# A change to a kernel

A Trainium2 kernel in raw Bass. Each change is traced through the code before it is run; then its result is given, and at the end why.

## The inputs

From the reference program:

~~~python
kernel_name = 'mk_recurrent_d2_jaxref_r8_0c68e0'
~~~

The reference program's inputs, by name, type and shape:

~~~text
L0_attn_x: float32 [16, 256, 128]
L0_attn_W: float32 [512, 128]
L0_attn_b: float32 [512]
L0_attn_ln_w: float32 [128]
L0_attn_ln_b: float32 [128]
L0_ffn_W_in: float32 [21840, 128]
L0_ffn_b_in: float32 [21840]
L0_ffn_W_out: float32 [128, 21840]
L1_attn_Wq: float32 [128, 128]
L1_attn_Wk: float32 [128, 128]
L1_attn_Wv: float32 [128, 128]
L1_attn_conv_q: float32 [128, 4]
L1_attn_conv_k: float32 [128, 4]
L1_attn_conv_v: float32 [128, 4]
L1_attn_Wb: float32 [16, 128]
L1_attn_Wa: float32 [16, 128]
L1_attn_A_log: float32 [16]
L1_attn_dt_bias: float32 [16]
L1_attn_Wg: float32 [128, 128]
L1_attn_norm_w: float32 [8]
L1_attn_Wo: float32 [128, 128]
L1_ffn_wqkv: float32 [2, 128, 1536]
L1_ffn_q_scale: float32 [2, 64]
L1_ffn_k_scale: float32 [2, 64]
L1_ffn_wo: float32 [2, 512, 128]
L1_ffn_ln_g: float32 [2, 128]
L1_ffn_ln_b: float32 [2, 128]
L1_ffn_w1: float32 [2, 128, 682]
L1_ffn_b1: float32 [2, 682]
L1_ffn_w2: float32 [2, 341, 128]
L1_ffn_b2: float32 [2, 128]
~~~

## The kernel

This version passes the check below. Parts that the changes do not touch are left out, as marked.

~~~python
import math
from contextlib import ExitStack
import numpy as np
import concourse.bass as bass
from concourse import mybir
F32 = mybir.dt.float32
BF16 = mybir.dt.bfloat16
U32 = mybir.dt.uint32
I32 = mybir.dt.int32
ALU = mybir.AluOpType
ACT = mybir.ActivationFunctionType
AX = mybir.AxisListType
P = 128
B, T, D = 16, 256, 128
# ... lines 15 to 20 left out
TREES, FAN, DEPTH = 4, 4, 5
TOP = 4
# ... lines 23 to 32 left out
LAYERS, HEADS, DH, WIN = 2, 8, 64, 64
# ... lines 34 to 44 left out
COLS = dict(b0=0, lnw=4, lnb=5, eps6=6, eps5=7, nw=8, lng=9, lnb1=11, b1=13, b2=25)
# ... lines 46 to 82 left out
        self.sem, self.per = ctx.semaphore(name), per
    def after(self, u, k=None):
        return u * self.per + (self.per if k is None else k)
class Chain:
    def __init__(self, ctx, nc, eng, name, per):
        self.sem, self.per, self.eng, self.n = ctx.semaphore(name), per, eng, 0
# ... lines 89 to 130 left out
def layer0_phase(nc, m, scr, a):
    with Phase(nc) as ctx:
        sb = lambda n, s, d=F32: ctx.enter_context(nc.sbuf_tensor(n, s, d))
        ps = lambda n, s, d=F32: ctx.enter_context(nc.psum_tensor(n, s, d))
        st = lambda n, per=1: Step(ctx, nc, n, per)
# ... lines 136 to 164 left out
        S = ps("l0_S", [P, GT, 256])
# ... lines 166 to 197 left out
        FIRST, LAST = -10, NT + 4
        ids = lambda ap: ap.rearrange("p j d -> p (j d)")
        on = lambda h: 0 <= h < NG
# ... lines 201 to 295 left out
        def _(pe):
# ... lines 297 to 359 left out
            def weigh(h, k):
# ... lines 361 to 369 left out
                elif d == 1:
# ... lines 371 to 405 left out
            def bias():
# ... lines 407 to 427 left out
            for g in range(NG + 5):
# ... lines 429 to 454 left out
                if g == NG + 4:
                    bias()
# ... lines 457 to 516 left out
        def _(act):
# ... lines 518 to 540 left out
            def squash(h, n):
                q = (1, 3, 0, 2)[n]
                act.wait_ge(gate_full.sem, gate_full.after(h, n + 1))
                if n == 3:
                    if h >= 3:
                        act.wait_ge(raised.sem, raised.after(h - 3))
                    ins = act.activation(go[:, h % 3, :], gate_ps[:], ACT.Tanh, bias=halfb[:, 2:3], scale=0.5)
                else:
                    if n == 0 and h:
                        act.wait_ge(c_ready.sem, c_ready.after(h - 1))
                    if q == 3:
                        ins = act.activation(gz[:], gate_ps[:], ACT.Tanh, bias=m["cols"][:, COLS["b0"] + 3:COLS["b0"] + 4])
                    else:
                        ins = act.activation((gi if q else gf)[:], gate_ps[:], ACT.Tanh, bias=halfb[:, q:q + 1], scale=0.5)
                ins.then_inc(gate_kept.sem, 1)
            def gelu_top(h, k):
# ... lines 557 to 562 left out
                act.activation(AT[0:wd, slot_of(k), :], log_ps[n % 2][0:wd, :], ACT.Gelu, bias=w["top_bias"][0:wd, k:k + 1]).then_inc(log_kept.sem, 1)
            def gelu(L, r):
# ... lines 565 to 567 left out
                for k in range(PICK):
                    p, f = k // FAN, k % FAN
                    z = rows[L][:, r % SLOTS, p, (FAN + f) * D:(FAN + f + 1) * D]
                    ins = act.activation(z, z, ACT.Copy, scale=actv[L][:, r % 2, k:k + 1])
                    if k % 4 == 3:
                        ins.then_inc(scaled[L].sem, 1)
            def put_rows(r):
                hx, hc, hm = (h if on(h) else None for h in (r, r - 3, r - 4))
                act.wait_ge(scaling.sem, scaling.after(norm_rounds.index(r)))
                put = lambda out, src, k: act.activation(out, src, ACT.Identity, bias=nmr[:, k:k + 1], scale=rstd[:, k:k + 1])
# ... lines 578 to 595 left out
            def tanh_n(h):
# ... lines 597 to 599 left out
                act.activation(ids(th[:]), tp[:], ACT.Tanh, scale=m["cols"][:, COLS["lnw"]:COLS["lnw"] + 1],
                               bias=m["cols"][:, COLS["lnb"]:COLS["lnb"] + 1]).then_inc(th_ready.sem, 1)
            def tanh_f(h):
# ... lines 603 to 605 left out
                act.activation(t_[:], acc[h % 2][:], ACT.Tanh, scale=0.5).then_inc(t_ready.sem, 1)
# ... lines 607 to 669 left out
        def _(dve):
            ch = Chain(ctx, nc, dve, "l0_dve", 0)
            four = lambda ap: ap.rearrange("p (a f) -> p a f", f=FAN)
            def dots(L, r):
# ... lines 674 to 678 left out
                for k in range(PICK):
                    row = rows[L][:, s, k // FAN, :]
                    z, bias = row[:, k % FAN * D:(k % FAN + 1) * D], row[:, 2 * FAN * D + k % FAN:2 * FAN * D + k % FAN + 1]
                    ins = dve.tensor_tensor_reduce(z, z, x, 1.0, bias, ALU.mult, ALU.add, accum_out=pick[L][:, r % 2, k:k + 1])
# ... lines 683 to 830 left out
def prepare_phase(nc, m, scr, a):
    with Phase(nc) as ctx:
        sb = lambda n, s, d=F32: ctx.enter_context(nc.sbuf_tensor("pr_" + n, s, d))
        ps = lambda n: ctx.enter_context(nc.psum_tensor("pr_" + n, [P, GW], F32))
        st = lambda n, per=1: Step(ctx, nc, "pr_" + n, per)
# ... lines 836 to 850 left out
        bank = [ps(f"ps{k}") for k in range(3)]
# ... lines 852 to 950 left out
        def _(act):
# ... lines 952 to 964 left out
            def roots(n):
                act.preload_act_table_set("natural_log_exp_and_others")
                act.wait_ge(ss_ready.sem, ss_ready.after(n))
                act.activation(lss[:], ss[:], ACT.Ln, bias=m["cols"][:, COLS["eps6"]:COLS["eps6"] + 1]).then_inc(logged.sem, 1)
# ... lines 969 to 971 left out
                act.activation(rt_ps[:, 0, :], lss[:, 0, :], ACT.Exp, scale=-0.5)
                act.activation(rt_ps[:, 1, :], lss[:, 1, :], ACT.Exp, scale=-0.5, bias=lnhd[:]).then_inc(rooted.sem, 1)
# ... lines 974 to 997 left out
            act.activation(soft[:, 0], zz[:, 0], ACT.Abs, bias=m["dt_compact"][:, 0:1])
            act.activation(soft[:, 1], zz[:, 1], ACT.Abs).then_inc(abs_ready.sem, 1)
            act.wait_ge(abs_ready.sem, 1)
            act.activation(soft, soft, ACT.Exp, scale=-1.0).then_inc(e_ready.sem, 1)
            act.wait_ge(e_ready.sem, 1)
            act.wait_ge(lnhd_set.sem, 1)
            act.activation(u, soft[:, 0], ACT.Ln, bias=one_[:, 1:2])
            act.activation(soft[:, 1], soft[:, 1], ACT.Ln, bias=one_[:, 0:1]).then_inc(log_ready.sem, 1)
            act.wait_ge(log_ready.sem, 1)
            act.activation(u, u, ACT.Exp, scale=-1.0).then_inc(part_ready.sem, 1)
# ... lines 1008 to 1011 left out
            act.activation(al[:], zz[:, 0], ACT.Exp, scale=neg[:, 1:2]).then_inc(al_ready.sem, 1)
            act.activation(be[:], zz[:, 1], ACT.Exp, scale=-1.0).then_inc(be_ready.sem, 1)
# ... lines 1014 to 1075 left out
        def _(dve):
            ch = Chain(ctx, nc, dve, "pr_dve", 0)
            link = ch.link
            def sums(n):
# ... lines 1080 to 1098 left out
            sums(0)
# ... lines 1100 to 1108 left out
            for n, (c, g) in enumerate(groups):
# ... lines 1110 to 1140 left out
                if n + 1 < N:
                    sums(n + 1)
# ... lines 1143 to 1159 left out
def local_phase(nc, m, scr, out):
    U = LAYERS * B
    with Phase(nc) as ctx:
        sb = lambda n, s, d=F32: ctx.enter_context(nc.sbuf_tensor("lo_" + n, s, d))
        ps = lambda n: ctx.enter_context(nc.psum_tensor("lo_" + n, [P, 512], F32))
        st = lambda n, per=1: Step(ctx, nc, "lo_" + n, per)
        NP = HEADS // 2
# ... lines 1167 to 1170 left out
        rn = sb("rn", [P, 2, 2, 2 * HEADS])
        c1, c2 = sb("c1", [P, 2, 2 * INNER]), sb("c2", [P, 2 * INNER])
        V, VE = sb("V", [P, 3, 2, INNER]), sb("VE", [P, 2, INNER])
        qT, kT = m["qT"], m["kT"]
        n1, n2 = 4 * NP * P, 2 * NP * T
        prob, pT = (m["shared"][:, z:z + n1].rearrange("p (j e k t) -> p j e k t", j=2, e=2, k=NP) for z in (0, n1))
        oT = m["shared"][:, 2 * n1:2 * n1 + n2].rearrange("p (v k t) -> p v k t", v=2, k=NP)
        yT = m["shared"][:, 2 * n1 + n2:2 * n1 + n2 + B * T].rearrange("p (u t) -> p u t", u=B)
        nmx, sums, rsum = sb("nmx", [P, 2, 2, NP]), sb("sums", [P, 2, 2 * NP]), sb("rsum", [P, 2, 2 * NP])
        y1s = [sb("y1", [P, T + 1]), m["pre"][:, 0:T + 1]]
        sqx, lnv, rstd, hn = sb("sqx", [P, T]), sb("lnv", [P, T]), sb("rstd", [P, T]), sb("hn", [P, T])
        n3 = 2 * n1 + n2 + B * T
        gg = m["shared"][:, n3:n3 + 3 * T].rearrange("p (k t) -> p k t", k=3)
        y2 = sb("y2", [P, T])
        NR = CB // 2
        ops, qo = m["de_ops"], m["de_qo"]
        S = sb("de_S", [P, NR, 2 * HD * HD])
        kS, outer = sb("de_kS", [P, 3, 2, HD, HD]), sb("de_outer", [P, 2, 2, HD, HD])
        part = sb("de_part", [P, 2 * HD * HD])
        pred, dv = sb("de_pred", [P, 32]), sb("de_dv", [P, 32])
        qS, o_, osq = sb("de_qS", [P, 2 * HB * 2 * HD * HD]), sb("de_o", [P, 2, HB, 2, 2 * HD]), sb("de_osq", [P, HB, 2, 2 * HD])
        oss, olog, orms = sb("de_oss", [P, 4 * HB]), sb("de_olog", [P, 4 * HB]), sb("de_orms", [P, 4 * HB])
        turned = sb("de_turned", [P, 2, 2, HD, CB])
        qk_ps = ctx.enter_context(nc.psum_tensor("lo_qk_ps", [P, 2, INNER], F32))
        q_ps, k_ps = qk_ps[:, 0, :], qk_ps[:, 1, :]
        v_ps, ft_ps, o_ps, h_ps = (ps(n) for n in ("v_ps", "ft_ps", "o_ps", "h_ps"))
        s_ps = ctx.enter_context(nc.psum_tensor("lo_s_ps", [P, 2, NP * P], F32))
        consts = st("consts")
        hT_in, VE_in = m["hT_in"], [st(f"VE_in{z}", 32) for z in (0, 1)]
        qk_full, v_full, sq_ready, v_kept, parts = st("qk_full", 2), st("v_full", 2), st("sq_ready", 2), st("v_kept", 2), st("rot_parts", 2)
        rn_ready, rot_ready = st("rn_ready"), st("rot_ready", 2)
        f2_full, q_kept, k_kept = st("qk_turned", 4), st("q_kept", 2), st("k_kept", 2)
        crossed, rotated = st("qk_crossed", 2), st("qk_rotated", 2)
        s_full, mx_ready, prob_ready, pn_ready = st("s_full", 2), st("mx_ready", 2), st("prob_ready", 4), st("pn_ready", 4)
        pt_full, pt_kept, pv_full, o_kept = st("pt_full", 4), st("pt_kept", 4), st("pv_full", 2), st("o_kept", 2)
        wo_full, y1_ready, xc_full, sqx_ready = st("wo_full"), st("y1_ready"), st("xc_full"), st("sqx_ready")
        var_full, rstd_ready, hn_ready = st("var_full"), st("rstd_ready"), st("hn_ready")
        g_full, gg_ready, u_ready, w2_full, y2_ready = st("g_full", 3), st("gg_ready", 3), st("u_ready", 3), st("w2_full"), st("y2_ready")
        t_full, t_kept = st("t_full"), st("t_kept")
        ops_in, qo_in, o_stored = m["ops_in"], m["qo_in"], [st(f"de_o_stored{z}", 32) for z in (0, 1)]
        ctx.used.append(m["gate_stored"].sem)
        ctx.used += [s.sem for n in ("hT_in", "ops_in", "qo_in", "ops_stored") for s in m[n]]
        S_ready, qS_read, o_ready, oss_ready, orms_ready, o_normed = (st("de_" + k) for k in ("S_ready", "qS_read", "o_ready", "oss_ready", "orms_ready", "o_normed"))
        olog_ready, o_summed = st("de_olog_ready"), st("de_o_summed")
# ... lines 1215 to 1220 stand in the diff
        y1_of = lambda w: y1s[w == LAST]
        ft_of = lambda x: s_ps[:, 1, 0:T] if x == LAST - 1 else ft_ps[:, 0:T]
        MIX = [(0, 0), (0, 1), (0, 2), (0, 3), (1, 0), (1, 1), (1, 3), (1, 2)]
        line = lambda ap, pat: ap.rearrange(f"{pat} -> p ({pat[2:]})")
        sq_l, c1_l, qT_l, kT_l = line(sq[:], "p a x"), line(c1[:], "p a x"), line(qT, "p a k t"), line(kT, "p a k t")
        part_at = lambda ap, q: ap[:, q * GW:(q + 1) * GW]
        u_buf = lambda n: part_at(c1_l, MIX[n][1]) if MIX[n][0] else yT[:, 2 * MIX[n][1]:2 * MIX[n][1] + 2, :].rearrange("p u t -> p (u t)")
        g_buf = lambda n: part_at(qT_l if MIX[n][0] else sq_l, MIX[n][1])
        x_buf = lambda n: part_at(c2[:], MIX[n][0]) if MIX[n][1] == 3 else part_at(kT_l, MIX[n][1]) if MIX[n][0] else yT[:, B // 2 + 2 * n:B // 2 + 2 * n + 2, :].rearrange("p u t -> p (u t)")
        mix_ps = [v_ps[:], v_ps[:], o_ps[:], q_ps, o_ps[:], h_ps[:], k_ps, o_ps[:]]
        tiles = lambda n: slice(8 * MIX[n][1] + MIX[n][0], 8 * MIX[n][1] + 8, 2)
        by_tile = lambda ap: ap.rearrange("p (s d) -> p s d", d=D)
        y_last, x_last = (z.rearrange("p (h s d) -> p h s d", h=2, d=D) for z in (sq_l[:, 0:2 * GW], c2[:]))
        sl_last = m["xn_tok"][:, NT - 8:NT, :].rearrange("p (s h) d -> p h s d", h=2)
        parts_in, x_in = [st(f"attn_parts_in{n}", 32) for n in range(8)], [st(f"x_in{n}", 16) for n in range(8)]
        blended, mixed, copied, product, silued = (st(k) for k in ("blended", "mixed", "copied", "product", "silued"))
        y_ready, ends, y_stored = st("y_ready"), st("last_product"), st("y_stored", 16)
        last_ready = st("last_ready")
        block = ctx.block()
        col = lambda k, i=0: m["cols"][:, COLS[k] + i:COLS[k] + i + 1]
        yin = lambda u: m["xT_pad"][:, u, TAPS - 1:] if u < B else yT[:, u - B, :]
        on = lambda u: 0 <= u < U
        @block.sync
        def _(sp):
            def load(c):
                at = c * CB // CT
                sp.wait_ge(m["ops_stored"][at % 2].sem, m["ops_stored"][at % 2].after(at // 2))
                sp.wait_ge(S_ready.sem, S_ready.after(NR * (c - 1) - 1))
                sp.wait_ge(o_ready.sem, o_ready.after(2 * (c - 2) + 1))
                load_chunk(sp, m, scr, c)
            def shift(u):
                if u >= B:
                    sp.wait_ge(y2_ready.sem, y2_ready.after(u - B))
                if u >= 2:
                    sp.wait_ge(v_full.sem, v_full.after(u - 2))
                    sp.wait_ge(qk_full.sem, qk_full.after(u - 2))
                src = yin(u)
                sp.dma_start(hT[0:64, u % 2, :], src[0:64, :]).then_inc(hT_in[u % 2].sem, 16)
                sp.dma_start(hT[64:P, u % 2, 1:T], src[64:P, 0:T - 1]).then_inc(hT_in[u % 2].sem, 16)
            def split_v(u):
                sp.wait_ge(v_kept.sem, v_kept.after(u))
                if u >= 2:
                    sp.wait_ge(pv_full.sem, pv_full.after(u - 2))
                sp.dma_start(VE[0:64, u % 2, :], V[0:64, u % 3, 1, :]).then_inc(VE_in[u % 2].sem, 16)
# ... lines 1265 to 1326 left out
        def _(pe):
# ... lines 1328 to 1346 left out
            def turn_qk(v, i, w):
# ... lines 1348 to 1357 left out
                elif dst is ft_ps:
# ... lines 1359 to 1362 left out
                elif v:
                    pe.wait_ge(o_kept.sem, o_kept.after(v - 1, 1))
                for k in range(NP):
# ... lines 1366 to 1368 left out
            def scores(v, j):
# ... lines 1370 to 1376 left out
                elif 2 * v + j:
                    pe.wait_ge(pn_ready.sem, 2 * (2 * v + j))
# ... lines 1379 to 1383 left out
                for k in range(NP):
                    for w in (0, 1):
                        for e in (0, 1):
# ... lines 1387 to 1391 left out
                            elif j:
# ... lines 1393 to 1397 left out
            def turn_prob(v, j, e):
                pe.wait_ge(pn_ready.sem, pn_ready.after(v, 2 * j + e + 1))
# ... lines 1400 to 1403 left out
                        pe.wait_ge(t_kept.sem, t_kept.after(v - 2 - B))
                elif (j, e) == (0, 1):
                    pe.wait_ge(pt_kept.sem, pt_kept.after(v, 1))
                elif v == LAST:
                    pass
                elif e == 0:
                    if v:
                        pe.wait_ge(y2_ready.sem, y2_ready.after(v - 1))
                else:
                    pe.wait_ge(q_kept.sem, q_kept.after(v + 1))
                for k in range(NP):
                    ins = pe.transpose(dst[:, k * P:(k + 1) * P], prob[:, j, e, k, :], m["ident"][:])
                ins.then_inc(pt_full.sem, 1)
            def weigh(v, j):
                par = v % 2
                pe.wait_ge(pt_kept.sem, pt_kept.after(v, 2 * j + 2))
                pe.wait_ge(v_kept.sem, v_kept.after(v))
                if j:
                    pe.wait_ge(VE_in[par].sem, VE_in[par].after(v // 2))
                if 2 * v + j:
                    pe.wait_ge(o_kept.sem, 2 * v + j)
                for k in range(NP):
                    for e in (0, 1):
                        hd = slice((2 * k + e) * DH, (2 * k + e + 1) * DH)
                        if j == 0:
                            ins = pe.matmul(o_ps[64 * e:64 * e + 64, k * P:(k + 1) * P], V[:, v % 3, 0, hd], pT[:, 0, e, k, :], start=True, stop=True)
                        else:
                            for w, src in ((0, VE[:, par, hd]), (1, V[:, v % 3, 1, hd])):
                                ins = pe.matmul(o_ps[64 * e:64 * e + 64, k * P + w * WIN:k * P + (w + 1) * WIN], src,
                                                pT[:, 1, e, k, w * WIN:(w + 1) * WIN], start=True, stop=True)
                ins.then_inc(pv_full.sem, 1)
            def out_proj(w):
                pe.wait_ge(o_kept.sem, o_kept.after(w))
                pe.wait_ge(pt_kept.sem, pt_kept.after(w, 3))
                if 0 < w < LAST:
                    pe.wait_ge(y2_ready.sem, y2_ready.after(w - 1))
                for k in range(NP):
                    ins = pe.matmul(h_of(w)[:, 0:T], m["wo"][:, w // B, k, :], oT[:, w % 2, k, :], start=(k == 0), stop=(k == NP - 1))
                ins.then_inc(wo_full.sem, 1)
            def center(w):
                if w == 0:
                    pe.wait_ge(consts.sem, 1)
                pe.wait_ge(y1_ready.sem, y1_ready.after(w))
                pe.matmul(h_of(w)[:, 0:T], m["center"][:, 0, :], y1_of(w)[:, 1:T + 1], start=True, stop=False)
# ... lines 1448 to 1453 stand in the diff
                if k == 0:
                    pe.wait_ge(hn_ready.sem, hn_ready.after(w))
                elif k == 1:
                    last = min(w + 2, U - 1)
                    pe.wait_ge(v_kept.sem, v_kept.after(last))
                    if w:
                        pe.wait_ge(u_ready.sem, u_ready.after(w - 1, 2))
                    if w == LAST - 1:
                        pe.wait_ge(copied.sem, copied.after(1))
                else:
                    if w < LAST:
                        pe.wait_ge(pt_kept.sem, pt_kept.after(w + 1, 2))
                    else:
                        pe.wait_ge(u_ready.sem, u_ready.after(w - 1))
                dst = (h_of(w), v_ps, ft_ps)[k]
                for side in (0, 1):
                    ins = pe.matmul(dst[0:n, side * T:(side + 1) * T], m["w1"][:, w // B, side * HID + at:side * HID + at + n], hn[:], start=True, stop=True)
                ins.then_inc(g_full.sem, 1)
            def contract(x):
                pe.wait_ge(u_ready.sem, u_ready.after(x))
                for k, (at, n) in enumerate(HCH):
                    ins = pe.matmul(h_of(x)[:, 0:T], m["w2"][0:n, x // B, k, :], gg[0:n, k, :], start=(k == 0), stop=(k == 2))
                ins.then_inc(w2_full.sem, 1)
            def turn_out(x):
                pe.wait_ge(y2_ready.sem, y2_ready.after(x))
                if x + 2 < U:
                    pe.wait_ge(k_kept.sem, k_kept.after(x + 2))
                elif x < LAST:
                    pe.wait_ge(pt_kept.sem, pt_kept.after(LAST))
                else:
                    pe.wait_ge(u_ready.sem, u_ready.after(LAST))
                for i in (0, 1):
                    ins = pe.transpose(ft_of(x)[:, i * P:(i + 1) * P], y2[:, i * P:(i + 1) * P], m["ident"][:])
                ins.then_inc(t_full.sem, 1)
            def mix(n):
                pe.wait_ge(blended.sem, blended.after(n))
                if n == 0:
                    pe.wait_ge(u_ready.sem, u_ready.after(LAST - 2))
                elif n == 1:
                    pe.wait_ge(copied.sem, copied.after(0))
                elif n == 2:
                    pe.wait_ge(o_kept.sem, o_kept.after(LAST))
                elif n == 4:
                    pe.wait_ge(copied.sem, copied.after(2))
                elif n == 5:
                    pe.wait_ge(y2_ready.sem, y2_ready.after(LAST - 1))
                elif n == 7:
                    pe.wait_ge(product.sem, product.after(0))
                else:
                    pe.wait_ge(pn_ready.sem, pn_ready.after(LAST))
# ... lines 1504 to 1577 left out
            turn_prob(LAST, 1, 1)
            hidden(LAST - 1, 0)
            weigh(LAST, 1)
            hidden(LAST - 1, 1)
            hidden(LAST - 1, 2)
            out_proj(LAST)
            mix(2)
            contract(LAST - 1)
            center(LAST)
            mix(3)
            variance(LAST)
            turn_out(LAST - 1)
            mix(4)
            hidden(LAST, 0)
            hidden(LAST, 1)
            hidden(LAST, 2)
            mix(5)
            contract(LAST)
            mix(6)
            turn_out(LAST)
            mix(7)
        @block.scalar
        def _(act):
            ch = Chain(ctx, nc, act, "lo_act", 1)
            def squares(u, i):
                n = 2 * u + i
                act.wait_ge(qk_full.sem, n + 1)
                if n >= 2:
                    act.wait_ge(parts.sem, n - 1)
                act.activation(sq[:, i, :], flat(qk_of(u, i)[:]), ACT.Square).then_inc(sq_ready.sem, 1)
            def keep_v(u, i):
                n = 2 * u + i
                act.wait_ge(v_full.sem, n + 1)
                if u >= 3:
                    act.wait_ge(pv_full.sem, pv_full.after(u - 3))
                    act.wait_ge(VE_in[(u - 3) % 2].sem, VE_in[(u - 3) % 2].after((u - 3) // 2))
                act.copy(V[:, u % 3, i, :], v_ps[:]).then_inc(v_kept.sem, 1)
            def exps(v, j):
                act.wait_ge(rn_ready.sem, rn_ready.after(v))
                for e in (0, 1):
                    act.wait_ge(mx_ready.sem, mx_ready.after(v, j + 1))
                    if v:
                        act.wait_ge(pn_ready.sem, pn_ready.after(v - 1, 2 * j + e + 1))
# ... lines 1621 to 1627 stand in the diff
                if v:
                    act.wait_ge(pv_full.sem, pv_full.after(v - 1, j + 1))
                act.copy(flat(pT[:, j, e, :, :]), prob_bank(v, 2 * j + e)).then_inc(pt_kept.sem, 1)
            def keep_o(v, j):
                act.wait_ge(pv_full.sem, pv_full.after(v, j + 1))
                if v >= 2:
                    act.wait_ge(wo_full.sem, wo_full.after(v - 2))
                act.copy(oT[:, v % 2, :, j * P:(j + 1) * P], o_ps[:].rearrange("p (k t) -> p k t", t=P)).then_inc(o_kept.sem, 1)
            def square_c(w):
                act.wait_ge(xc_full.sem, xc_full.after(w))
                if w:
                    act.wait_ge(var_full.sem, var_full.after(w - 1))
                act.activation(sqx[:], h_of(w)[:, 0:T], ACT.Square).then_inc(sqx_ready.sem, 1)
            def root(w):
                ch.begin(w)
                act.wait_ge(var_full.sem, var_full.after(w))
                ch.link(act.activation(lnv[:], h_of(w)[:, T:2 * T], ACT.Ln, bias=col("eps5")))
                if w:
                    act.wait_ge(hn_ready.sem, hn_ready.after(w - 1))
                act.activation(rstd[:], lnv[:], ACT.Exp, scale=-0.5).then_inc(rstd_ready.sem, 1)
                ch.end()
            def keep_k(v, i):
                act.wait_ge(f2_full.sem, f2_full.after(v, 2 * i + 2))
                if v >= 2:
                    act.wait_ge(s_full.sem, s_full.after(v - 2))
                act.copy(kT[:, v % 2, :, i * P:(i + 1) * P], qk_bank(2 * i + 1)[:].rearrange("p (k t) -> p k t", t=P)).then_inc(k_kept.sem, 1)
            def keep_q(v, i):
                act.wait_ge(f2_full.sem, f2_full.after(v, 2 * i + 1))
                if (v, i) == (0, 0):
                    act.wait_ge(m["gate_stored"].sem, m["gate_stored"].after(NG - 1))
                if v >= 2:
                    act.wait_ge(s_full.sem, s_full.after(v - 2))
                act.copy(qT[:, v % 2, :, i * P:(i + 1) * P], qk_bank(2 * i)[:].rearrange("p (k t) -> p k t", t=P)).then_inc(q_kept.sem, 1)
            def norm_roots(u):
                act.wait_ge(ss_floored.sem, ss_floored.after(u))
                act.activation(lns[:], ssf[:], ACT.Ln).then_inc(ss_logged.sem, 1)
                act.wait_ge(ss_logged.sem, ss_logged.after(u))
                if u >= 2:
                    act.wait_ge(rot_ready.sem, rot_ready.after(u - 2))
                act.activation(rn[:, u % 2, :, :].rearrange("p a h -> p (a h)"), lns[:], ACT.Exp, scale=-0.5).then_inc(rn_ready.sem, 1)
            def gelu(w, k):
                at, n = HCH[k]
                act.wait_ge(g_full.sem, g_full.after(w, k + 1))
                if w:
                    act.wait_ge(w2_full.sem, w2_full.after(w - 1))
                src = (h_of(w), v_ps, ft_ps)[k]
                c = 6 * (w // B) + 3 + k
                act.activation(gg[0:n, k, :], src[0:n, T:2 * T], ACT.Gelu, bias=m["b1"][0:n, c:c + 1]).then_inc(gg_ready.sem, 1)
            def o_roots(h):
                act.wait_ge(oss_ready.sem, oss_ready.after(h))
                if h:
                    act.wait_ge(o_normed.sem, o_normed.after(h - 1))
                act.activation(olog[:], oss[:], ACT.Ln, scale=1.0 / HD, bias=col("eps5")).then_inc(olog_ready.sem, 1)
                act.wait_ge(olog_ready.sem, olog_ready.after(h))
                act.activation(orms[:], olog[:], ACT.Exp, scale=-0.5).then_inc(orms_ready.sem, 1)
            def keep_out(x):
                act.wait_ge(t_full.sem, t_full.after(x - B))
                act.copy(sized(m["xn_tok"][:, (x - B) * 2:(x - B) * 2 + 2, :]), ft_ps[:, 0:T]).then_inc(t_kept.sem, 1)
            def silu_quad(a):
                act.wait_ge(t_kept.sem, t_kept.after(4 * a + 3))
                z = sized(m["xn_tok"][:, 8 * a:8 * a + 8, :])
                act.activation(z, z, ACT.Silu).then_inc(silued.sem, 1)
            def silu_kept():
                act.wait_ge(t_kept.sem, t_kept.after(LAST - 2 - B))
                z = sized(m["xn_tok"][:, NT - 8:NT - 4, :])
                act.activation(z, z, ACT.Silu).then_inc(silued.sem, 1)
            def silu_out(x):
                act.wait_ge(t_full.sem, t_full.after(x - B))
                act.activation(sized(m["xn_tok"][:, (x - B) * 2:(x - B) * 2 + 2, :]), ft_of(x), ACT.Silu).then_inc(silued.sem, 1)
            for t in range(U):
                act.preload_act_table_set("natural_log_exp_and_others")
                if on(t - 2):
# ... lines 1700 to 1709 stand in the diff
                if on(t):
                    keep_v(t, 0)
                if on(t - 2):
                    keep_pT(t - 2, 1, 0)
                    keep_pT(t - 2, 1, 1)
                if on(t - 1):
                    keep_k(t - 1, 1)
                if on(t - 2):
                    keep_o(t - 2, 1)
                if on(t - 1):
                    exps(t - 1, 0)
                if on(t - 3) and t - 3 >= B:
                    keep_out(t - 3)
                if on(t):
                    squares(t, 1)
                    keep_v(t, 1)
                if on(t - 2):
                    square_c(t - 2)
                if on(t - 1):
                    keep_pT(t - 1, 0, 0)
                if on(t - 2):
                    root(t - 2)
                    o_roots(t - 2)
                if on(t):
                    norm_roots(t)
                if on(t - 1):
                    keep_pT(t - 1, 0, 1)
                if on(t - 2):
                    gelu(t - 2, 0)
                    gelu(t - 2, 1)
                    gelu(t - 2, 2)
            act.preload_act_table_set("natural_log_exp_and_others")
            exps(LAST - 1, 1)
            keep_q(LAST, 0)
            keep_o(LAST - 1, 0)
            keep_k(LAST, 0)
            o_roots(LAST - 1)
            keep_q(LAST, 1)
            keep_pT(LAST - 1, 1, 0)
            keep_pT(LAST - 1, 1, 1)
            keep_k(LAST, 1)
            keep_o(LAST - 1, 1)
            exps(LAST, 0)
            keep_out(LAST - 2)
# ... lines 1754 to 1759 left out
            keep_o(LAST, 0)
            keep_pT(LAST, 1, 0)
            keep_pT(LAST, 1, 1)
            keep_o(LAST, 1)
# ... lines 1764 to 1779 left out
        def _(pool):
# ... lines 1781 to 1787 left out
            def recur(n):
                p, r = n // NR % 2, n % NR
                if r == 0:
                    pool.wait_ge(ops_in[p].sem, ops_in[p].after(n // NR // 2))
                now, new = S[:, n % NR], S[:, (n + 1) % NR]
                both = now.rearrange("p (g v k) -> p g v k", g=2, k=HD).unsqueeze(1).broadcast_to([P, 3, 2, HD, HD])
                link(pool.tensor_tensor(kS[:], both, by_key(n, U0, 3), ALU.mult))
                z = kS[:, 0:2].rearrange("p i g v k -> p (i g v) k")
                link(pool.tensor_tensor(z[:, :, 0:4], z[:, :, 0:4], z[:, :, 4:8], ALU.add))
                link(pool.tensor_tensor(z[:, :, 0:2], z[:, :, 0:2], z[:, :, 2:4], ALU.add))
                link(pool.tensor_tensor(pred[:], z[:, :, 0], z[:, :, 1], ALU.add))
                link(pool.tensor_tensor(dv[:], ops[:, p, r, W0:W0 + 32], pred[:], ALU.subtract))
                link(pool.tensor_tensor(outer[:], dv[:].rearrange("p (i g v) -> p i g v", g=2, v=HD).unsqueeze(4).broadcast_to([P, 2, 2, HD, HD]), by_key(n, K0, 2), ALU.mult))
                z = outer[:].rearrange("p i g v k -> p i (g v k)")
                link(pool.tensor_tensor(part[:], z[:, 0], z[:, 1], ALU.add))
                if n >= NR - 1:
                    pool.wait_ge(qS_read.sem, qS_read.after((n + 1 - NR) // HB))
                pool.tensor_tensor(new, part[:], kS[:, 2].rearrange("p g v k -> p (g v k)"), ALU.add).then_inc(S_ready.sem, 1)
                pool.wait_ge(S_ready.sem, S_ready.after(n))
            def scale_k(u, i):
                pool.wait_ge(parts.sem, parts.after(u, i + 1))
                pool.wait_ge(rn_ready.sem, rn_ready.after(u))
                z = c1[:, i, INNER:].rearrange("p (h j) -> p h j", j=DH)
                pool.tensor_tensor(z, z, rn[:, u % 2, i, HEADS:].unsqueeze(2).broadcast_to([P, HEADS, DH]), ALU.mult).then_inc(rot_ready.sem, 1)
                pool.wait_ge(rot_ready.sem, rot_ready.after(u, i + 1))
            for t in range(U + 0):
                if on(t):
                    recur(HB * t + 0)
                    recur(HB * t + 1)
                    scale_k(t, 0)
                    recur(HB * t + 2)
                    recur(HB * t + 3)
                    scale_k(t, 1)
            for k, n in enumerate((0, 1, 4, 5, 2)):
                y = by_tile(u_buf(n))
                if MIX[n][0]:
                    pool.wait_ge(product.sem, product.after(n - 4))
                else:
                    pool.wait_ge(copied.sem, copied.after(n))
                    pool.wait_ge(silued.sem, silued.after(n))
                    link(pool.tensor_tensor(y, y, m["xn_tok"][:, tiles(n), :], ALU.mult))
                pool.wait_ge(x_in[n].sem, 16)
                pool.tensor_tensor(y, y, by_tile(x_buf(n)), ALU.add).then_inc(y_ready.sem, 1)
# ... lines 1831 to 1837 stand in the diff
                dve.wait_ge(qo_in[p].sem, qo_in[p].after(h // 4))
                dve.wait_ge(S_ready.sem, S_ready.after(HB * h + HB - 2))
                states = S[:, n0:n0 + HB].unsqueeze(2).broadcast_to([P, HB, 2, 2 * HD * HD])
                q = qo[:, p, 0, n0:n0 + HB].rearrange("p n i (g k) -> p (n i g) k", k=HD).unsqueeze(2).broadcast_to([P, 4 * HB, HD, HD])
                dve.tensor_tensor(qS[:].rearrange("p (a v k) -> p a v k", v=HD, k=HD), states, q, ALU.mult).then_inc(qS_read.sem, 1)
                dve.wait_ge(qS_read.sem, qS_read.after(h))
            def answer(h, part):
                p, n0 = h // 2 % 2, HB * (h % 2)
                o = o_[:, h % 2]
                if part == 0:
                    dve.tensor_reduce(o.rearrange("p n i x -> p (n i x)"), qS[:].rearrange("p (a k) -> p a k", k=HD), AX.X, ALU.add).then_inc(o_summed.sem, 1)
                    return
                dve.wait_ge(o_summed.sem, o_summed.after(h))
                dve.tensor_tensor(o, o, qo[:, p, 1, n0:n0 + HB], ALU.add).then_inc(o_ready.sem, 1)
                dve.wait_ge(o_ready.sem, o_ready.after(h))
                chd.link(dve.tensor_tensor(osq[:], o, o, ALU.mult))
                if h:
                    dve.wait_ge(orms_ready.sem, orms_ready.after(h - 1))
                dve.tensor_reduce(oss[:], osq[:].rearrange("p n i (g v) -> p (n i g) v", v=HD), AX.X, ALU.add).then_inc(oss_ready.sem, 1)
            def o_normalise(h):
                c = h // 2
                dve.wait_ge(orms_ready.sem, orms_ready.after(h))
                if c >= 2:
                    dve.wait_ge(o_stored[c % 2].sem, o_stored[c % 2].after(c // 2 - 1))
                at = 2 * HB * (h % 2)
                dst = turned[:, c % 2, :, :, at:at + 2 * HB].rearrange("p g v t -> p t g v")
                r = orms[:].rearrange("p (t g) -> p t g", g=2).unsqueeze(3).broadcast_to([P, 2 * HB, 2, HD])
                dve.tensor_tensor(dst, o_[:, h % 2].rearrange("p n i (g v) -> p (n i) g v", v=HD), r, ALU.mult).then_inc(o_normed.sem, 1)
            def sums_of(u, i):
                n = 2 * u + i
                dve.wait_ge(sq_ready.sem, n + 1)
                if i == 0 and u:
                    dve.wait_ge(ss_floored.sem, ss_floored.after(u - 1))
                ins = dve.tensor_reduce(ss[:, i, :], sq[:, i, :].rearrange("p (h j) -> p h j", j=DH), AX.X, ALU.add)
                if i:
                    ins.then_inc(ss_summed.sem, 1)
                    dve.wait_ge(ss_summed.sem, ss_summed.after(u))
            def floors(u):
                if u:
                    dve.wait_ge(ss_logged.sem, ss_logged.after(u - 1))
                dve.tensor_scalar(ssf[:], ss[:].rearrange("p a h -> p (a h)"), 1e-24, None, ALU.max).then_inc(ss_floored.sem, 1)
            H2 = DH // 2
            heads_of = lambda u, i: qk_of(u, i)[:].rearrange("p a (h j) -> p a h j", j=DH)
            turned_heads = c2[:].rearrange("p (a h j) -> p a h j", a=2, j=DH)
            rot = lambda u, i, c, j0, j1: m["tab"][:, u // B, :, c, i, j0:j1].unsqueeze(2).broadcast_to([P, 2, HEADS, j1 - j0])
            def cross(u, i):
                n, heads = 2 * u + i, heads_of(u, i)
                dve.wait_ge(sq_ready.sem, n + 1)
                if n:
                    dve.wait_ge(parts.sem, n)
                dve.tensor_tensor(turned_heads[:, :, :, 0:H2], heads[:, :, :, H2:DH], rot(u, i, 1, 0, H2), ALU.mult)
                dve.tensor_tensor(turned_heads[:, :, :, H2:DH], heads[:, :, :, 0:H2], rot(u, i, 1, H2, DH), ALU.mult).then_inc(crossed.sem, 1)
            def along(u, i):
                dve.wait_ge(crossed.sem, crossed.after(u, i + 1))
                dve.tensor_tensor(heads_of(u, i), heads_of(u, i), rot(u, i, 0, 0, DH), ALU.mult).then_inc(rotated.sem, 1)
            def add_parts(u, i):
                dve.wait_ge(rotated.sem, rotated.after(u, i + 1))
                if u:
                    dve.wait_ge(f2_full.sem, f2_full.after(u - 1, 2 * i + 2))
                dve.tensor_tensor(c1[:, i, :], flat(qk_of(u, i)[:]), c2[:], ALU.add).then_inc(parts.sem, 1)
            def maxima(v, j):
                dve.wait_ge(s_full.sem, s_full.after(v, j + 1))
                dve.wait_ge(rn_ready.sem, rn_ready.after(v))
                if v:
                    dve.wait_ge(prob_ready.sem, prob_ready.after(v - 1, 2 * j + 2))
                chm.link(dve.tensor_reduce(flat(nmx[:, j]), s_of(v, j)[:].rearrange("p e (k t) -> p (e k) t", t=P), AX.X, ALU.max, negate=True))
                dve.tensor_tensor(nmx[:, j], nmx[:, j], rn[:, v % 2, j, 0:HEADS].rearrange("p (k e) -> p e k", e=2), ALU.mult).then_inc(mx_ready.sem, 1)
            def normalise(v, j):
                if v == 0 and j == 0:
                    for k in (0, 1):
# ... lines 1908 to 1918 stand in the diff
                    dve.tensor_tensor(prob[:, j, e], z, rsum[:, j, at].unsqueeze(2).broadcast_to([P, NP, P]), ALU.mult).then_inc(pn_ready.sem, 1)
            def residual(w):
                dve.wait_ge(wo_full.sem, wo_full.after(w))
                dve.tensor_tensor(y1_of(w)[:, 1:T + 1], yin(w), h_of(w)[:, 0:T], ALU.add).then_inc(y1_ready.sem, 1)
            def normed(w):
                dve.wait_ge(rstd_ready.sem, rstd_ready.after(w))
                if w:
                    dve.wait_ge(g_full.sem, g_full.after(w - 1))
                dve.scalar_tensor_tensor(hn[:], h_of(w)[:, 0:T], col("lng", w // B), rstd[:], ALU.mult, ALU.mult).then_inc(hn_ready.sem, 1)
            def gate(w, k):
                at, n = HCH[k]
                dve.wait_ge(gg_ready.sem, gg_ready.after(w, k + 1))
                src = (h_of(w), v_ps, ft_ps)[k]
                c = 6 * (w // B) + k
                dve.scalar_tensor_tensor(gg[0:n, k, :], src[0:n, 0:T], m["b1"][0:n, c:c + 1], gg[0:n, k, :], ALU.add, ALU.mult).then_inc(u_ready.sem, 1)
            def output(x):
                dve.wait_ge(w2_full.sem, w2_full.after(x))
                if x > B:
                    dve.wait_ge(t_full.sem, t_full.after(x - 1 - B))
                dst = yT[:, x, :] if x < B else y2[:]
                dve.scalar_tensor_tensor(dst, h_of(x)[:, 0:T], col("b2", x // B), y1_of(x)[:, 1:T + 1], ALU.add, ALU.add).then_inc(y2_ready.sem, 1)
            def blend(n):
                dve.wait_ge(parts_in[n].sem, 32)
                dve.scalar_tensor_tensor(u_buf(n), u_buf(n), col("nw"), g_buf(n), ALU.mult, ALU.mult).then_inc(blended.sem, 1)
            def copy_mix(n):
                dve.wait_ge(mixed.sem, mixed.after(n))
                dve.tensor_copy(u_buf(n), mix_ps[n]).then_inc(copied.sem, 1)
            def multiply(n):
                dve.wait_ge(mixed.sem, mixed.after(n))
                dve.wait_ge(silued.sem, silued.after(MIX[n][1]))
                dve.tensor_tensor(by_tile(u_buf(n)), by_tile(mix_ps[n]), m["xn_tok"][:, tiles(n), :], ALU.mult).then_inc(product.sem, 1)
            def add_x(n):
                dve.wait_ge(product.sem, product.after(2))
                dve.wait_ge(x_in[n].sem, 16)
                dve.tensor_tensor(u_buf(n), u_buf(n), x_buf(n), ALU.add).then_inc(last_ready.sem, 1)
            def multiply_last(s0, s1, k):
                dve.wait_ge(mixed.sem, mixed.after(6))
                dve.wait_ge(silued.sem, silued.after(k))
                z = qk_ps[:].rearrange("p h (s d) -> p h s d", d=D)
                dve.tensor_tensor(y_last[:, :, s0:s1, :], z[:, :, s0:s1, :], sl_last[:, :, s0:s1, :], ALU.mult).then_inc(ends.sem, 1)
            def add_last(s0, s1, k):
                dve.wait_ge(ends.sem, k)
                for n in (3, 6):
                    dve.wait_ge(x_in[n].sem, 16)
# ... lines 1963 to 2066 left out
def lay_out(v):
# ... lines 2068 to 2074 left out
    at = [(FAN ** d - 1) // (FAN - 1) for d in range(DEPTH + 2)]
# ... lines 2076 to 2086 left out
    bias = np.concatenate([lv(b_in, d).reshape(-1) for d in range(TOP)])[place]
# ... lines 2088 to 2090 left out
    for k in range(12):
# ... lines 2092 to 2096 left out
        a["top_bias"][:z.stop - z.start, k] = bias[z]
# ... lines 2098 to 2133 left out
    scale = base[None] ** ((t - T // 2) / f(WIN // 2))[:, None]
    scale = np.concatenate([scale, scale], axis=-1)
    sign = np.concatenate([-np.ones(DH // 2, f), np.ones(DH // 2, f)])
    cos, sin = np.cos(freq), np.sin(freq) * sign
    rot = np.stack([np.stack([8 * cos * scale, 8 * sin * scale]), np.stack([cos / scale, sin / scale])])
# ... lines 2139 to 2171 left out
def program(nc, a, out):
    tok = lambda ap: ap.rearrange("(n p) d -> p n d", p=P)
    with ExitStack() as keep:
        res = lambda k, s: keep.enter_context(nc.sbuf_tensor(k, s, F32))
        m = {k: res(k, s) for k, s in dict(cols=[P, NCOL], ident=[P, P], xn_tok=[P, NT, D], xT_pad=[P, B, PADT], pre=[P, PRE]).items()}
        at = 0
# ... lines 2178 to 2182 left out
        at = 0
        for k, s in WIDE.items():
# ... lines 2185 to 2188 left out
            elif len(s) == 4:
# ... lines 2190 to 2213 left out
~~~

## The check

Each version is built for the chip and then run in the instruction-level simulator with its race detector on. The run must end, and the outputs must be finite and agree with the reference within bounds. A version can fail by a data race, a semaphore race, a deadlock, NaN or inf, wrong values, a read of memory that it has not written, or a refusal by the build. The simulator fills memory that was never written with NaN and refuses most reads of bytes that still belong to an earlier tile.

## Change 1, to the kernel above

~~~diff
--- before.py
+++ after.py
@@ -1215,6 +1215,7 @@
         LAST = U - 1
         qk_of = lambda u, i: s_ps if (u, i) == (0, 1) else qk_ps
         qk_bank = lambda k: o_ps if k == 2 else ft_ps
+        sum_at = lambda v, j: sums[:, j, :] if v == LAST else h_ps[:, T + 2 * NP * j:T + 2 * NP * (j + 1)]
         prob_bank = lambda v, k: s_ps[:, k - 2, :] if v == LAST and k >= 2 else (ft_ps, ft_ps, h_ps, o_ps)[k][:]
         s_of = lambda v, j: qk_ps if (v, j) == (LAST, 1) else s_ps
         h_of = lambda w: s_ps[:, 0, :] if w == LAST else h_ps[:]
@@ -1448,6 +1449,8 @@
                 pe.matmul(h_of(w)[:, 0:T], m["center"][:, 1, :], y1_of(w)[:, 0:T], start=False, stop=True).then_inc(xc_full.sem, 1)
             def variance(w):
                 pe.wait_ge(sqx_ready.sem, sqx_ready.after(w))
+                if w < LAST - 1:
+                    pe.wait_ge(pn_ready.sem, pn_ready.after(w + 1, 2))
                 pe.matmul(h_of(w)[:, T:2 * T], m["mean_mat"][:], sqx[:], start=True, stop=True).then_inc(var_full.sem, 1)
             def hidden(w, k):
                 at, n = HCH[k]
@@ -1621,7 +1624,7 @@
                     for k in range(NP):
                         here = s_of(v, j)[:, e, k * P:(k + 1) * P]
                         ins = act.activation(here, here, ACT.Exp,
-                                             scale=rn[:, v % 2, j, 2 * k + e:2 * k + e + 1], bias=nmx[:, j, e, k:k + 1], accum_out=sums[:, j, e * NP + k:e * NP + k + 1])
+                                             scale=rn[:, v % 2, j, 2 * k + e:2 * k + e + 1], bias=nmx[:, j, e, k:k + 1], accum_out=sum_at(v, j)[:, e * NP + k:e * NP + k + 1])
                     ins.then_inc(prob_ready.sem, 1)
             def keep_pT(v, j, e):
                 act.wait_ge(pt_full.sem, pt_full.after(v, 2 * j + e + 1))
@@ -1700,10 +1703,10 @@
                     exps(t - 2, 1)
                 if on(t - 1):
                     keep_q(t - 1, 0)
+                if on(t - 2):
+                    keep_o(t - 2, 0)
                 if on(t):
                     squares(t, 0)
-                if on(t - 2):
-                    keep_o(t - 2, 0)
                 if on(t - 1):
                     keep_k(t - 1, 0)
                     keep_q(t - 1, 1)
@@ -1831,7 +1834,7 @@
         @block.vector
         def _(dve):
             ss_summed = st("ss_summed")
-            rsum_ready = st("rsum_ready", 4)
+            rsum_ready = st("rsum_ready", 3)
             chd, chm = Chain(ctx, nc, dve, "de_dve", 0), Chain(ctx, nc, dve, "lo_dve_max", 0)
             def query(h):
                 p, n0 = h // 2 % 2, HB * (h % 2)
@@ -1908,11 +1911,18 @@
                         dve.wait_ge(m["ops_stored"][k].sem, m["ops_stored"][k].after(T // CT // 2 - 1))
                 for e in (0, 1):
                     at, n = slice(e * NP, (e + 1) * NP), 2 * j + e + 1
-                    if v:
-                        dve.wait_ge(pn_ready.sem, pn_ready.after(v - 1, n))
-                    dve.wait_ge(prob_ready.sem, prob_ready.after(v, n))
-                    dve.reciprocal(rsum[:, j, at], sums[:, j, at]).then_inc(rsum_ready.sem, 1)
-                    dve.wait_ge(rsum_ready.sem, rsum_ready.after(v, n))
+                    if j == 0:
+                        if v:
+                            dve.wait_ge(pn_ready.sem, pn_ready.after(v - 1, n))
+                        dve.wait_ge(prob_ready.sem, prob_ready.after(v, n))
+                        dve.reciprocal(rsum[:, 0, at], sum_at(v, 0)[:, at]).then_inc(rsum_ready.sem, 1)
+                        dve.wait_ge(rsum_ready.sem, rsum_ready.after(v, n))
+                    elif e == 0:
+                        if v:
+                            dve.wait_ge(pn_ready.sem, pn_ready.after(v - 1, 4))
+                        dve.wait_ge(prob_ready.sem, prob_ready.after(v, 4))
+                        dve.reciprocal(rsum[:, 1, :], sum_at(v, 1)).then_inc(rsum_ready.sem, 1)
+                        dve.wait_ge(rsum_ready.sem, rsum_ready.after(v, 3))
                     if v:
                         dve.wait_ge(pt_full.sem, pt_full.after(v - 1, n))
                     z = s_of(v, j)[:, e, :].rearrange("p (k t) -> p k t", t=P)
~~~

### Trace

1. Hunks in order.
 - `sum_at` places the row sums for v < LAST in `h_ps` columns T+8j to T+8j+8. With T=256 and NP=4 that is 256..263 for j=0 and 264..271 for j=1. v=LAST keeps SBUF `sums`.
 - `variance(w)` gains a wait on `pn_ready.after(w + 1, 2)` for w < LAST-1.
 - `exps` sends `accum_out` to `sum_at`.
 - In the ACT loop `keep_o(t - 2, 0)` moves ahead of `squares(t, 0)`.
 - `rsum_ready` goes from 4 to 3 per unit.
 - `normalise` keeps two reciprocals for j=0 and does one of eight columns for j=1.

2. Operands. `h_ps` is [P, 512] F32, 2048 bytes per partition, one bank. The last column used is 271, so nothing is out of bounds. ACT writes fp32 to PSUM and DVE reads one PSUM tensor in the reciprocal; both are legal by the Trainium skill's PSUM page. U = 32 and LAST = 31, so v=31 uses SBUF on both the write and the read side. Names match.

3. `rsum_ready` counts. Unit 0: j=0, e=0 gives 1, awaited `after(0,1)`=1. e=1 gives 2, awaited 2. j=1 gives 3, awaited `after(0,3)`=3. Unit 1 continues at 4, 5, 6, awaited 3+1, 3+2, 3+3. Unit 31 ends at 96. Every wait equals the count of increments issued so far. For j=1, e=1 the removed `prob_ready` wait is covered by `prob_ready.after(v, 4)` at e=0, and the removed `pn_ready` wait by `pn_ready.after(v - 1, 4)`.

4. Are sums j=1 overwritten before they are read? `turn_prob(v, 1, 0)` fills all of `h_ps` through `prob_bank`. It waits `pn_ready.after(v, 3)`, which the DVE raises after the single reciprocal has read all eight j=1 columns. Separate reciprocals would have lost the e=1 half; the merge prevents that.

5. Are sums j=0 overwritten? Take unit 5. On ACT in trip t=6, `exps(5, 0)` follows `keep_pT(4, 1, 0)`, which consumed the previous `h_ps` contents. `out_proj(4)` and `center(4)` write columns 0..255 only. `variance(4)` writes 256..511 and now waits `pn_ready.after(5, 2)` = 22, reached only after both j=0 reciprocals have read. Bytes are preserved. At w=29 the wait is `after(30, 2)` and still present. At w=30 it is absent, but unit 31's sums lie in SBUF.

6. Earlier writers of those bytes. `exps(5, 1)` opens trip 7, after `gelu(4, 0)` read columns 256..511 on the same queue, having waited `g_full`. So `hidden(4, 0)` is complete. No byte overlap is found here.

7. Does the new wait deadlock? In a trip, ACT issues `exps(t-1, 0)`, `square_c(t-2)`, `keep_pT(t-1, 0, 0)`, `root(t-2)`. `keep_pT` needs `pt_full`, hence `pn_ready.after(t-1, 1)`, before `root` can feed `normed(t-2)`. Since that order worked, the DVE calls `normalise(t-1, 0)` ahead of `normed(t-2)`, and e=1 lies in the same call. Its `prob_ready` comes from `exps` ahead of `square_c`. No cycle shows; the PE and DVE main loops are left out, so this is not fully proved.

8. The moved `keep_o(t-2, 0)` waits `pv_full`, from `weigh(t-2, 0)`, and `wo_full.after(t-4)`. `weigh` waits `pt_kept.after(v, 2)`, raised in the previous trip, and an earlier `o_kept`. Nothing in its printed body needs `squares(t, 0)`. The PE order that would settle this is left out.

9. Next, the bank instead of the bytes. The Trainium skill's PSUM page says two engines on one bank and quadrant at once collide even at disjoint columns, reads included. All accesses here cover overlapping quadrants of the single `h_ps` bank. Is `exps(5, 0)` ordered with `out_proj(4)`? `out_proj(4)` waits `o_kept.after(4)` and `pt_kept.after(4, 3)`. ACT raises the last of these in `keep_o(4, 1)`, and the next ACT call is `exps(5, 0)`, which waits on `rn_ready`, `mx_ready` and `pn_ready.after(4, ...)`. None of these names `wo_full`, and `out_proj` names no `prob_ready`. The PE may therefore write columns 0..255 while ACT writes 256..263.

10. Could queue order close it? If PE issued `out_proj(4)` before `scores(5, 0)`, the matmuls finish in order, and `s_full` to `mx_ready` would order that pair. That leaves `residual(4)`, a DVE read of columns 0..255, and `center(4)`, which waits only `y1_ready`. Unless PE issued `center(4)` too before `scores(5, 0)`, for it to avoid `exps(5, 0)` and the reciprocals, `residual(4)` would have to follow all of `normalise(5, 0)` on DVE or PE would need another wait. In the former case the newly added `variance` wait would be superfluous. Its presence suggests otherwise, though the left-out order decides.

11. The same question for `exps(5, 1)`. It starts right after `gelu(4, 2)` on ACT. `contract(4)` waits `u_ready.after(4)` and writes `h_ps[:, 0:T]`; `output(4)` then reads it on DVE. The waits in `exps` are `rn_ready`, `mx_ready` and the previous unit's `pn_ready`; none names `w2_full` or `y2_ready`. `turn_prob(5, 1, 0)` has `y2_ready.after(v - 1)`, but that comes after the exponentials. A DVE order placing `maxima(5, 1)` after `output(4)` would separate them, but no printed line does so.

12. Previously `exps` touched `s_ps` or `qk_ps` banks and SBUF, so `h_ps` had one owner at a time: `gate` follows `gg_ready`, `normed` follows `rstd_ready`, `center` follows `y1_ready`. The new accumulators add a second user, and the only added wait, in `variance`, protects bytes 256 onward, not the bank.

13. Weighing. Values, counts and byte lifetimes close. The finding is possible simultaneous access to the `h_ps` bank by ACT accumulator writes against `out_proj`, `center` or `contract`, and DVE reciprocals against `center`. The left-out queue orders might separate them, so the forecast is uncertain, but printed waits do not: a PSUM bank conflict is the likeliest first failure.

Verdict before the run: it fails with a data race (chance of passing: 42 in 100).

### Result

The version failed with a data race.

~~~text
PsumBankConflict: PSUM bank conflict (core 0): DVE READ(lo_h_ps) and the earlier Activation WRITE(lo_h_ps) both use PSUM bank 5, partitions 0-31, and nothing orders them: the earlier instruction is Activation instruction #1491 and engine DVE is only synchronized with Activation instructions through #1487.
Prior Instruction I-15632 : ACT Activation out=[dt.float32@lo_s_ps_set+896:[[1024, 128], [1, 128]], dt.float32@lo_h_ps_set+263:[[512, 128], [1, 1]]] in=[dt.float32@lo_s_ps_set+896:[[1024, 128], [1, 128]], dt.float32@lo_nmx_set+7:[[16, 128], [1, 1]], dt.float32@lo_rn_set+7:[[64, 128], [1, 1]], 0] func=ActivationFunctionType.Exp  update:S[lo_prob_ready]++1
Current Instruction I-21249 : DVE Reciprocal wait:S[lo_prob_ready]>=1 out=[dt.float32@lo_rsum_set:[[16, 128], [1, 4]]] in=[dt.float32@lo_h_ps_set+256:[[512, 128], [1, 4]]]  update:S[lo_rsum_ready]++1
~~~

## Trying a fix

In unit 0, DVE `reciprocal` for j=0, e=0 reads `h_ps` columns 256..259 after `prob_ready` >= 1, which covers Activation only through #1487. Activation #1491 is the last e=1 exponential (k=3) of the same `exps(0, 0)`; its `accum_out` writes column 263 of PSUM bank 5. Moving the sums into PSUM set this off: one call's halves share a bank. One reciprocal per j, after both halves, closes it. The sums also need a bank nobody else uses meanwhile. `h_ps` is not one, by steps 9 to 11 of the trace. `o_ps` is one for j=0: ACT runs `keep_o(v - 1, 1)` before `exps(v, 0)`, and `weigh(v, 0)` waits for `pt_kept.after(v, 2)`. For j=1 no printed bank is free, so those sums return to SBUF, and the `variance` wait guards nothing.

~~~diff
--- before.py
+++ after.py
@@ -1216,5 +1216,5 @@
         qk_of = lambda u, i: s_ps if (u, i) == (0, 1) else qk_ps
         qk_bank = lambda k: o_ps if k == 2 else ft_ps
-        sum_at = lambda v, j: sums[:, j, :] if v == LAST else h_ps[:, T + 2 * NP * j:T + 2 * NP * (j + 1)]
+        sum_at = lambda v, j: sums[:, j, :] if j or v == LAST else o_ps[:, 0:2 * NP]
         prob_bank = lambda v, k: s_ps[:, k - 2, :] if v == LAST and k >= 2 else (ft_ps, ft_ps, h_ps, o_ps)[k][:]
         s_of = lambda v, j: qk_ps if (v, j) == (LAST, 1) else s_ps
@@ -1450,6 +1450,4 @@
             def variance(w):
                 pe.wait_ge(sqx_ready.sem, sqx_ready.after(w))
-                if w < LAST - 1:
-                    pe.wait_ge(pn_ready.sem, pn_ready.after(w + 1, 2))
                 pe.matmul(h_of(w)[:, T:2 * T], m["mean_mat"][:], sqx[:], start=True, stop=True).then_inc(var_full.sem, 1)
             def hidden(w, k):
@@ -1835,5 +1833,5 @@
         def _(dve):
             ss_summed = st("ss_summed")
-            rsum_ready = st("rsum_ready", 3)
+            rsum_ready = st("rsum_ready", 2)
             chd, chm = Chain(ctx, nc, dve, "de_dve", 0), Chain(ctx, nc, dve, "lo_dve_max", 0)
             def query(h):
@@ -1912,16 +1910,10 @@
                 for e in (0, 1):
                     at, n = slice(e * NP, (e + 1) * NP), 2 * j + e + 1
-                    if j == 0:
+                    if e == 0:
                         if v:
-                            dve.wait_ge(pn_ready.sem, pn_ready.after(v - 1, n))
-                        dve.wait_ge(prob_ready.sem, prob_ready.after(v, n))
-                        dve.reciprocal(rsum[:, 0, at], sum_at(v, 0)[:, at]).then_inc(rsum_ready.sem, 1)
-                        dve.wait_ge(rsum_ready.sem, rsum_ready.after(v, n))
-                    elif e == 0:
-                        if v:
-                            dve.wait_ge(pn_ready.sem, pn_ready.after(v - 1, 4))
-                        dve.wait_ge(prob_ready.sem, prob_ready.after(v, 4))
-                        dve.reciprocal(rsum[:, 1, :], sum_at(v, 1)).then_inc(rsum_ready.sem, 1)
-                        dve.wait_ge(rsum_ready.sem, rsum_ready.after(v, 3))
+                            dve.wait_ge(pn_ready.sem, pn_ready.after(v - 1, 2 * j + 2))
+                        dve.wait_ge(prob_ready.sem, prob_ready.after(v, 2 * j + 2))
+                        dve.reciprocal(rsum[:, j, :], sum_at(v, j)).then_inc(rsum_ready.sem, 1)
+                        dve.wait_ge(rsum_ready.sem, rsum_ready.after(v, j + 1))
                     if v:
                         dve.wait_ge(pt_full.sem, pt_full.after(v - 1, n))
~~~

Each reciprocal now follows all eight exponentials of its j, and `rsum_ready` counts two per unit, awaited as `after(v, j + 1)`. The eight `o_ps` columns are read before `pn_ready` lets `turn_prob` and then `weigh(v, 0)` proceed. The next `turn_qk` into `o_ps` likely waits for `o_kept.after(v - 1, 1)`. What remains is a left-out branch of `turn_qk`, or the moved `keep_o(t - 2, 0)` meeting a PE order that needs `squares(t, 0)` first. Passing looks likely. Chance of passing: 82 in 100.

The patched version failed with a data race.

~~~text
RaceCondition: Single-core race (core 0)
WRITE(lo_o_ps) without proper synchronization with prior op READ(lo_o_ps) which is Activation instruction #1481, but this WRITE is only synchronized with Activation instructions through #1480.
Prior Instruction I-15587 : ACT TensorCopy wait:S[lo_qk_turned]>=3 out=[dt.float32@wide_set+6996:[[12336, 128], [256, 4], [1, 128]]] in=[dt.float32@lo_o_ps_set:[[512, 128], [1, 512]]]  update:S[lo_q_kept]++1
Current Instruction I-15594 : ACT Activation wait:S[lo_mx_ready]>=1 out=[dt.float32@lo_s_ps_set:[[1024, 128], [1, 128]], dt.float32@lo_o_ps_set:[[512, 128], [1, 1]]] in=[dt.float32@lo_s_ps_set:[[1024, 128], [1, 128]], dt.float32@lo_nmx_set:[[16, 128], [1, 1]], dt.float32@lo_rn_set:[[64, 128], [1, 1]], 0] func=ActivationFunctionType.Exp 
~~~

### A second try, on top of the first

The first fault is gone: its cause held, but the first patch fell short by relying on Activation queue order. The message names two Activation instructions. #1481 is the `q_kept` copy `keep_q(0, 1)`, which reads all of `o_ps`. The current write is the first exponential of `exps(0, 0)`, whose `accum_out` goes to column 0 of `o_ps`, while it is synchronized only through #1480. Queue order does not wait for that read to finish. For v >= 1 the same gap lies after `keep_o(v - 1, 1)`, the last reader before `exps(v, 0)`. The repair must wait for these readers: `q_kept.after(0)`, which is 2, for unit 0, and `o_kept.after(v - 1)`, which is 2v, afterwards. Unit LAST keeps SBUF and needs neither.

~~~diff
--- before.py
+++ after.py
@@ -1616,4 +1616,8 @@
             def exps(v, j):
                 act.wait_ge(rn_ready.sem, rn_ready.after(v))
+                if j == 0 and v == 0:
+                    act.wait_ge(q_kept.sem, q_kept.after(0))
+                elif j == 0 and v < LAST:
+                    act.wait_ge(o_kept.sem, o_kept.after(v - 1))
                 for e in (0, 1):
                     act.wait_ge(mx_ready.sem, mx_ready.after(v, j + 1))
~~~

Both awaited counts come from copies issued earlier in the same ACT queue, so the waits cannot deadlock by themselves, and no later increment can precede them. They cover all earlier ACT reads of `o_ps`, including `keep_pT(v - 1, 1, 1)`. The next PE writer, `weigh(v, 0)`, still follows the reciprocal through `pn_ready` and `pt_kept`. The remaining risk is a left-out branch of `turn_qk` for v >= 1, or the moved `keep_o(t - 2, 0)`, neither of which the stopped run had reached. Chance of passing: 84 in 100.

The patched version passed the check.

The run confirms that one reciprocal per j and waits for the last `o_ps` readers satisfy the check; the patched version was not run on a chip. It cures both faults. The second try's "The first fault is gone" was not yet shown when it was written: that run stopped at the first exponential, before any reciprocal of unit 0, and only the passing run shows it. The patch gives up the PSUM place of the j=1 sums and the j=0 overlap of the e=0 reciprocal with the e=1 exponentials. "no printed bank is free" and "`h_ps` is not one" rest on left-out queue orders, which steps 10 and 11 leave open. No run tested `h_ps` for j=1 with whole-call reciprocals.

## Why change 1 failed

The columns of the two halves are disjoint, so no byte is shared. The deciding rule is that PSUM must be ordered by bank and quadrant; the Trainium skill's PSUM page states it, and the first message applies it. Before the change `sums` lay in SBUF, which has no such rule, and the `Exp` outputs of each e filled a bank of their own in `s_ps` or `qk_ps`.

The first patch brought a second fault, of bytes this time. Two ACT instructions that touch the same bytes, at least one of them writing, need a wait or an explicit drain that shows the first has finished, directly or through another engine: queue order starts them in turn but does not show that. Once the sums lay in `o_ps`, a copy out of that bank and the accumulator write behind it on ACT were such a pair.

A chip would be harmed by the first fault if the two accesses overlap: the page measures ScalarE writes against VectorE reads at disjoint columns as `PSUM_COLLISION`, and says that colliding readers mostly get wrong data.

The trace in hindsight. The forecast was right. The bank rule was found in step 9, but the pair was missed: steps 9 to 13 name `out_proj`, `center` and `contract` as the other party, whereas the run met ACT's e=1 accumulator against DVE's e=0 reciprocal, both inside `exps`/`normalise` of unit 0. Step 5 closed the j=0 sums on bytes alone, and step 4 saw the e=0/e=1 split only for j=1. Steps 5 and 6 also took ACT queue order as enough between a read of `h_ps` (`keep_pT(4, 1, 0)`, `gelu(4, 0)`) and the accumulator write behind it; the second message shows that queue order alone is not enough, so step 13's claim that byte lifetimes close was not proved. Whether left-out orders cover the pair with `gelu(4, 0)` was not run. The printed bodies of `exps` and `normalise` already show no wait that orders the e=1 exponentials before the e=0 reciprocal; as the DVE main loop is left out, it is the message that settles that nothing else orders them. Steps 7, 8, 10 and 11 rest on left-out queue orders, and step 10 infers one from a wait's presence. The passing run bears out step 8: `keep_o(t - 2, 0)` kept its new place. Whether the other `h_ps` pairs were unordered was not run; in the patched version no sum enters `h_ps`.

To carry over. When an accumulator moves from SBUF into a PSUM bank, check every semaphore raised midway through the producer's sequence: a consumer on another engine, released by the first half, can read the bank while the second half still writes it, and in the same quadrant that is a conflict even at other columns. Then check the bank's earlier readers too, those on the producer's own engine included.
